# A change to a kernel

A Trainium2 kernel in raw Bass. Each change is traced through the code before it is run; then its result is given, and at the end why.

## The inputs

From the reference program:

~~~python
kernel_name = 'mk_perceiver_d2_seqx_r4_04de15'
~~~

The reference program's inputs, by name, type and shape:

~~~text
x: float32 [1, 256, 512]
ctx_2048: float32 [1, 4096, 512]
L0_xattn_ln_w: float32 [512]
L0_xattn_ln_b: float32 [512]
L0_xattn_wq: float32 [2048, 512]
L0_xattn_wq_scale: float32 []
L0_xattn_q_in_scale: float32 [512]
L0_xattn_wqx: float32 [2048, 512]
L0_xattn_wqx_scale: float32 []
L0_xattn_qx_in_scale: float32 [512]
L0_xattn_wk: float32 [1024, 512]
L0_xattn_wk_scale: float32 []
L0_xattn_k_in_scale: float32 [512]
L0_xattn_wv: float32 [1024, 512]
L0_xattn_wv_scale: float32 []
L0_xattn_v_in_scale: float32 [512]
L0_xattn_w_kv_x: float32 [2048, 512]
L0_xattn_qln_w: float32 [128]
L0_xattn_qln_b: float32 [128]
L0_xattn_kln_w: float32 [128]
L0_xattn_kln_b: float32 [128]
L0_xattn_qxln_w: float32 [128]
L0_xattn_qxln_b: float32 [128]
L0_xattn_kxln_w: float32 [128]
L0_xattn_kxln_b: float32 [128]
L0_xattn_wproj: float32 [512, 4096]
L0_xattn_proj_w_scale: float32 []
L0_xattn_proj_in_scale: float32 []
L0_xattn_proj_smooth: float32 [4096]
L0_attn_W_Q: float32 [16, 128, 512]
L0_attn_W_K: float32 [16, 128, 512]
L0_attn_W_V: float32 [16, 128, 512]
L0_attn_W_O: float32 [16, 512, 128]
L0_ffn_gate_w: float32 [2048, 512]
L0_ffn_up_w: float32 [2048, 512]
L0_ffn_down_w: float32 [512, 2048]
L1_xattn_Wq: float32 [512, 512]
L1_xattn_bq: float32 [512]
L1_xattn_Wkv: float32 [512, 1024]
L1_xattn_bkv: float32 [1024]
L1_xattn_Wp: float32 [512, 512]
L1_xattn_bp: float32 [512]
L1_attn_wq: float32 [2048, 512]
L1_attn_wk: float32 [512, 512]
L1_attn_wv: float32 [512, 512]
L1_attn_wo: float32 [512, 2048]
L1_ffn_gate_w: float32 [32, 512]
L1_ffn_w_gate_up: float32 [32, 512, 704]
L1_ffn_w_down: float32 [32, 352, 512]
L1_ffn_ws_gate_up: float32 [512, 1408]
L1_ffn_ws_down: float32 [704, 512]
~~~

## The kernel

This version passes the check below. Parts that the changes do not touch are left out, as marked.

~~~python
from contextlib import ExitStack
import concourse.bass as bass
import numpy as np
from concourse import mybir
F32 = mybir.dt.float32
BF16 = mybir.dt.bfloat16
U8 = mybir.dt.uint8
U16 = mybir.dt.uint16
U32 = mybir.dt.uint32
ALU = mybir.AluOpType
ACT = mybir.ActivationFunctionType
AX = mybir.AxisListType
P = 128
# ... lines 14 to 16 left out
KC = DM // P
D = 128
# ... lines 19 to 45 left out
    def sb(self, name, shape, dt=F32):
        return self.memory.enter_context(self.nc.sbuf_tensor(f"{self.name}_{name}", shape, dt))
# ... lines 48 to 57 left out
class Chain:
# ... lines 59 to 64 left out
    def settle(self, ins):
        self.after(ins)
        self.n += 1
        self.eng.sem_inc(self.sem, 1)
def fp8_round(dve, link, y, power, shifted, out):
# ... lines 70 to 72 left out
    link(dve.tensor_tensor(out, shifted, power, ALU.subtract))
def layernorm_stage(nc, name, C, x, xT, xn=None, second=None):
    with Stage(nc, name) as st:
        keep = xn if xn is not None else st.sb("xn", [P, NT, DM])
# ... lines 77 to 83 left out
        rounds = 2 if second is not None else 1
        with nc.Block() as block:
            @block.vector
            def _(dve):
                link = Chain(dve, s_dve).after
                for r in range(rounds):
# ... lines 90 to 96 left out
                    for t in range(NT):
                        link(dve.tensor_scalar(keep[:, t, :], src[:, t, :], mv[:, t, 0:1], rstd[:, t:t + 1],
                                               ALU.subtract, ALU.mult))
                dve.nop().then_inc(s_norm, 1)
                dve.wait_ge(s_tp, 1)
                for kc in range(KC):
                    src = tp[kc // 2][:, kc % 2, :]
                    if second is None:
# ... lines 105 to 121 left out
def self_attention_stage(nc, C, qT, kT, v, inv_smooth, cat):
    scale = D**-0.5
    with Stage(nc, "self") as st:
        q = [st.sb(f"q{e}", [P, 2, TOK]) for e in range(2)]
        k = [st.sb(f"k{e}", [P, TOK]) for e in range(2)]
        val = [st.sb(f"val{e}", [P, NT, D]) for e in range(2)]
# ... lines 128 to 133 left out
        scaled = [st.sb(f"scaled_out{e}", [P, 2, TOK]) for e in range(2)]
# ... lines 135 to 139 left out
        with nc.Block() as block:
            @block.gpsimd
            def _(pool):
                with pool.Fori(0, NG // 2) as i:
                    for e in range(2):
                        pool.wait_ge(s_out, i * 4 + (2 * e + 2))
                        pool.sem_inc(s_free, 1)
# ... lines 147 to 149 left out
                        pool.tensor_copy(val[e][:, :, :], v[:, :, bass.ds(i * (2 * D) + e * D, D)]).then_inc(s_in, 1)
            @block.tensor
            def _(pe):
                pe.sem_inc(s_out, 4)
                pe.sem_inc(s_tp, 4)
# ... lines 155 to 183 left out
            def _(act):
                act.sem_inc(s_exp, 8)
                act.sem_inc(s_pt, 4)
                with act.Fori(0, NG // 2) as i:
                    for n in range(4):
# ... lines 189 to 191 left out
                        for t in range(NT):
                            act.activation(prob[n][:, t, :], scores[n][:, t, :], ACT.Exp, bias=shift[:, n, t:t + 1],
                                           scale=scale, accum_out=total[:, n, t:t + 1]).then_inc(s_exp, 1)
# ... lines 195 to 199 left out
            def _(dve):
                PER = 4 * 3 + 2 * 2
                dve.sem_inc(s_norm, 4)
                dve.sem_inc(s_put, 2)
                with dve.Fori(0, NG // 2) as i:
                    chain = Chain(dve, s_dve, i * PER)
                    link = chain.after
                    for n in range(4):
                        dve.wait_ge(s_sc, i * 4 + (n + 1))
                        link(dve.tensor_reduce(peak[:, n, :], scores[n][:, :, :], AX.X, ALU.max))
                        dve.tensor_scalar(shift[:, n, :], peak[:, n, :], -scale, None, ALU.mult).then_inc(s_sh, 1)
# ... lines 211 to 216 left out
                    for e in range(2):
                        heads = bass.ds(i * 4 + 2 * e, 2)
                        dve.wait_ge(s_out, i * 4 + (2 * e + 6))
                        link(dve.tensor_tensor(scaled[e][:, :, :], out[e][:, :, :],
                                               inv_smooth[:, heads].unsqueeze(2).to_broadcast([P, 2, TOK]), ALU.mult))
                        link(dve.tensor_scalar(cat[:, heads, :], scaled[e][:, :, :], FP8_MAX, -FP8_MAX, ALU.min, ALU.max))
                        dve.sem_inc(s_put, 1)
                    assert chain.n == PER, chain.n
def wide_cross_attention_stage(nc, C, ctxT, s_ctx, wkv_dram, q_dram, vecs, inv_smooth, cat):
    scale = D**-0.5
# ... lines 227 to 231 left out
    with Stage(nc, "wide") as st:
        w = [st.sb(f"w{i}", [P, KC, 2 * D]) for i in range(2)]
        q = st.sb("q", [P, COLS])
        keys = [st.sb(f"keys{i}", [P, 4, D]) for i in range(2)]
        keysT = st.sb("keysT", [P, 4, P])
        values = [st.sb(f"values{i}", [P, 4, D]) for i in range(VR)]
# ... lines 238 to 250 left out
        a = [st.ps(f"a{i}", [P, 2, 2 * D]) for i in range(2)]
# ... lines 252 to 261 left out
        with nc.Block() as block:
# ... lines 263 to 272 left out
            def _(pool):
# ... lines 274 to 276 left out
                for m in range(N):
# ... lines 278 to 291 left out
                    pool.sem_inc(s_sum, 1)
# ... lines 293 to 376 left out
            def _(act):
                def keep(n, h):
# ... lines 379 to 384 left out
                    act.copy(keys[n % 2][:, 2 * h:2 * h + 2, :], a[h][:, :, :D])
                    act.copy(values[n % VR][:, 2 * h:2 * h + 2, :], a[h][:, :, D:]).then_inc(s_kv, 1)
# ... lines 387 to 395 left out
                def exponential(m):
                    act.wait_ge(s_sub, m + 1)
                    act.activation(s[m % SR][:, :, :], s[m % SR][:, :, :], ACT.Exp, scale=scale).then_inc(s_exp, 1)
                def keep_turned(n):
# ... lines 400 to 402 left out
                    act.activation(keysT[:, :, :], b[:, :, :], ACT.Identity, bias=vecs[:, 7:8], scale=vecs[:, 6:7]).then_inc(s_kt, 1)
# ... lines 404 to 418 left out
            def _(dve):
# ... lines 420 to 429 left out
                def normalise(n):
                    dve.wait_ge(s_std, n + 1)
                    link(dve.reciprocal(rstd[:, :], std[:, :]))
                    for j in range(4):
                        row = keys[n % 2][:, j, :]
                        ins = dve.tensor_scalar(row, row, mv[:, j, 0:1], rstd[:, j:j + 1], ALU.subtract, ALU.mult)
                    ins.then_inc(s_kn, 1)
                def maximum(n):
# ... lines 438 to 446 left out
                    dve.sem_inc(s_top, 1)
# ... lines 448 to 450 left out
                def keep_peak(g):
                    dve.wait_ge(s_row, g + 1)
                    link(dve.tensor_copy(peak_rows[:, :], f[:, :, :].rearrange("p a b -> p (a b)")))
                    dve.sem_inc(s_pr, 1)
                def shift(m):
                    dve.tensor_tensor(s[m % SR][:, :, :], s[m % SR][:, :, :],
                                      peak_rows[:, :].unsqueeze(1).to_broadcast([P, 4, COLS]), ALU.subtract).then_inc(s_sub, 1)
                def put(g, piece):
# ... lines 459 to 463 left out
                    elif piece == 1:
                        dve.wait_ge(s_o, QPG * (g + 1))
                        link(dve.tensor_tensor(out[:, :], out[:, :], o[g % 2][:, :], ALU.mult))
                        dve.sem_inc(s_put, 1)
# ... lines 468 to 474 left out
                def add(m):
# ... lines 476 to 483 left out
                    dve.sem_inc(s_half, 1)
# ... lines 485 to 506 left out
def fp8_output_stage(nc, cat, w_dram, wscale, x):
    CH = 4
    NCH = 2 * NH // CH
    NRAW, NSPLIT = 3, 4
    with Stage(nc, "oproj") as st:
# ... lines 512 to 514 left out
        raw = [st.sb(f"raw{i}", [P, CH, DM]) for i in range(NRAW)]
        hi = [st.sb(f"hi{i}", [P, CH, DM], F32R) for i in range(NSPLIT)]
        lo = [st.sb(f"lo{i}", [P, CH, DM], F32R) for i in range(NSPLIT)]
        acc = [st.ps(f"acc{t}", [P, DM]) for t in range(NT)]
        s_raw = [st.sem(f"raw_loaded{i}") for i in range(NRAW)]
        s_q, s_mm, s_hi, s_lo, s_dve = (st.sem(n) for n in ("rounded", "products", "high", "low", "dve"))
        with nc.Block() as block:
            @block.sync
            def _(sp):
                for c in range(NCH):
                    if c >= NRAW:
                        sp.wait_ge(s_lo, c - NRAW + 1)
                    sp.dma_start(raw[c % NRAW][:, :, :], w_dram[c]).then_inc(s_raw[c % NRAW], 16)
            @block.scalar
            def _(act):
                for c in range(NCH // 2, NCH):
                    act.copy(lhs[:, CH * c:CH * (c + 1), :], cat[:, CH * c:CH * (c + 1), :]).then_inc(s_q, 1)
                for c in range(NCH):
                    act.wait_ge(s_raw[c % NRAW], 16 * (c // NRAW + 1))
                    if c >= NSPLIT:
                        act.wait_ge(s_mm, c - NSPLIT + 1)
                    act.copy(hi[c % NSPLIT][:, :, :], raw[c % NRAW][:, :, :]).then_inc(s_hi, 1)
            @block.vector
            def _(dve):
                link = Chain(dve, s_dve).after
                for c in range(NCH):
# ... lines 541 to 545 left out
                    link(dve.tensor_tensor(lo[c % NSPLIT][:, :, :], raw[c % NRAW][:, :, :], hi[c % NSPLIT][:, :, :].bitcast(F32),
                                           ALU.subtract))
                    dve.sem_inc(s_lo, 1)
# ... lines 549 to 553 left out
            def _(pe):
                pe.wait_ge(s_q, NCH // 2)
                for c in range(NCH):
                    pe.wait_ge(s_lo, c + 1)
                    for j in range(CH):
                        for t in range(NT):
                            pe.matmul(acc[t][:, :], lhs[:, CH * c + j, t * P:(t + 1) * P], hi[c % NSPLIT][:, j, :],
                                      start=(c == 0 and j == 0), stop=False)
                            mm = pe.matmul(acc[t][:, :], lhs[:, CH * c + j, t * P:(t + 1) * P], lo[c % NSPLIT][:, j, :],
                                           start=False, stop=(c == NCH - 1 and j == CH - 1))
                    mm.then_inc(s_mm, 1)
def mx_dequantise(dve, link, src, stat, power, shifted, out):
    NB = DM // 32
    def blocks(a):
# ... lines 568 to 570 left out
    link(dve.tensor_reduce(stat[:, 0, :], blocks(src), AX.X, ALU.max, apply_absolute_value=True))
    link(dve.tensor_scalar(stat[:, 1, :], stat[:, 0, :], 1.0 / FP8_MAX, 1e-30, ALU.mult, ALU.max))
    link(dve.reciprocal(stat[:, 2, :], stat[:, 1, :]))
    link(dve.tensor_tensor(blocks(shifted), blocks(src), spread(stat[:, 2, :]), ALU.mult))
    link(dve.tensor_scalar(power.bitcast(U32), shifted.bitcast(U32), 0x7F800000, None, ALU.bitwise_and))
    link(dve.tensor_scalar(power, power, FP8_LEAST_NORMAL, ROUND_FP8, ALU.max, ALU.mult))
    if out is None:
        return dve.tensor_tensor(shifted, shifted, power, ALU.add)
    link(dve.tensor_tensor(shifted, shifted, power, ALU.add))
    link(dve.tensor_tensor(shifted, shifted, power, ALU.subtract))
    return dve.tensor_tensor(blocks(out), blocks(shifted), spread(stat[:, 1, :]), ALU.mult)
FFN_UNITS = 48
def causal_attention_stage(nc, C, xT, A, x, ffn_weights):
    scale = D**-0.5
# ... lines 585 to 589 left out
    with Stage(nc, "causal") as st:
        raw = [st.sb(f"raw{e}", [P, DM]) for e in range(2)]
# ... lines 592 to 596 left out
        wqkv = [st.sb(f"wqkv{e}", [P, 3, KC, 2 * D]) for e in range(2)]
# ... lines 598 to 600 left out
        v = st.sb("v", [P, NT, 2, D])
# ... lines 602 to 616 left out
        s_raw = [st.sem(f"unit_loaded{e}") for e in range(2)]
# ... lines 618 to 621 left out
        with nc.Block() as block:
            @block.sync
            def _(sp):
                with sp.Fori(0, NP // 2) as i:
                    for e in range(2):
# ... lines 627 to 631 left out
                        for n in range(UP):
                            sp.wait_ge(s_q, i * (2 * UP) + (e * UP + n + 1))
                            sp.dma_start(raw[n % 2][:, :], A["ffn_units"][bass.ds(i * (2 * UP) + (e * UP + n), 1)]
                                         .rearrange("a p n -> (a p) n")).then_inc(s_raw[n % 2], 16)
            @block.gpsimd
            def _(pool):
# ... lines 638 to 643 left out
                pool.sem_inc(s_deq, 2)
                with pool.Fori(0, NP // 2) as i:
                    for e in range(2):
                        for n in range(UP):
# ... lines 648 to 650 left out
                            pool.tensor_tensor(sh, sh, power[n % 2][:, :], ALU.subtract).then_inc(s_less, 1)
# ... lines 652 to 658 left out
            def _(pe):
                pe.sem_inc(s_acc, 2)
                pe.sem_inc(s_tp, TC)
# ... lines 662 to 665 left out
                with pe.Fori(0, NP // 2) as i:
                    for e in range(2):
# ... lines 668 to 677 left out
                        for j in range(3):
                            m = 3 * e + j
                            pe.wait_ge(s_pc, i * 6 + (m + 1))
                            for u in range(2):
                                for kc in range(KC):
                                    if j < 2:
                                        mm = pe.matmul(pp[m % 2][:, u, :], wqkv[e][:, j, kc, u * D:(u + 1) * D], xT[:, kc, :],
# ... lines 685 to 725 left out
            def _(act):
                act.sem_inc(s_pc, 2)
                act.sem_inc(s_pt, 1)
# ... lines 729 to 753 left out
            def _(dve):
                for started in (s_ms, s_z):
                    dve.sem_inc(started, 1)
                PER = 6 + UP * 6
                dve.wait_ge(s_mk, 3)
                dve.sem_inc(s_q, 2)
                with dve.Fori(0, NP // 2) as i:
                    for e in range(2):
                        chain = Chain(dve, s_dve, i * (2 * PER) + e * PER)
                        link = chain.after
                        def unit(n):
                            dve.wait_ge(s_raw[n % 2], i * (16 * UP) + (16 * (e * UP // 2 + n // 2 + 1)))
                            dve.wait_ge(s_deq, i * (2 * UP) + (e * UP + n + 1))
                            mx_dequantise(dve, link, raw[n % 2][:, :], stat[n % 2], power[n % 2][:, :], shifted[n % 2][:, :], None) \
# ... lines 768 to 770 left out
                        for u in range(2):
# ... lines 772 to 774 left out
                            dve.scalar_tensor_tensor(out=masked[u][:, :, :], in0=sc[u][:, :, :], scalar=scale,
# ... lines 776 to 795 left out
def ffn_stage(nc, C, xn, weights, x):
    NF = 4
    with Stage(nc, "ffn") as st:
# ... lines 799 to 813 left out
        with nc.Block() as block:
# ... lines 815 to 834 left out
            def _(act):
# ... lines 836 to 841 left out
                for n, (f, t) in enumerate(steps):
# ... lines 843 to 845 left out
                    act.activation(e_neg[n % 2][:, :], gate[n % 2][:, :], ACT.Exp, scale=-1.0).then_inc(s_e, 1)
# ... lines 847 to 899 left out
def int8_round(dve, link, src, stat, tmp):
    nb = stat.shape[2]
    def blocks(a):
# ... lines 903 to 905 left out
    link(dve.tensor_reduce(stat[:, 0, :], blocks(src), AX.X, ALU.max, apply_absolute_value=True))
    link(dve.tensor_scalar(stat[:, 1, :], stat[:, 0, :], 1.0 / 127.0, 1e-8, ALU.mult, ALU.max))
    link(dve.reciprocal(stat[:, 2, :], stat[:, 1, :]))
    link(dve.tensor_tensor(blocks(tmp), blocks(src), spread(stat[:, 2, :]), ALU.mult))
    link(dve.tensor_scalar(tmp, tmp, -127.0, ROUND_INT, ALU.max, ALU.add))
    return lambda out: dve.tensor_scalar(out, tmp, ROUND_INT + 127.0, ROUND_INT, ALU.min, ALU.subtract)
def int8_queries_stage(nc, C, w, bias, s_in, xT, qrows, qscale):
    HD = 32
    with Stage(nc, "xq") as st:
# ... lines 915 to 920 left out
        with nc.Block() as block:
# ... lines 922 to 936 left out
            def _(dve):
                link = Chain(dve, s_dve).after
                dve.wait_ge(s_in, 32)
                for t in range(NT):
# ... lines 941 to 948 left out
                    dve.sem_inc(s_q, 1)
# ... lines 950 to 964 left out
def int8_cross_attention_stage(nc, C, A, ctxT, s_ctx, qrows, qscale, outT):
    HD, HC, CC = 32, 4, 4
    NS = SC // 512
    LN255 = float(np.log(255.0))
    with Stage(nc, "int8") as st:
# ... lines 970 to 973 left out
        q = st.sb("q", [P, HC, TOK], BF16)
        qs = st.sb("qs", [P, NT, HC])
        vT = st.sb("vT", [P, SC])
        values = st.sb("values", [P, NCT, P], BF16)
        keys = st.sb("keys", [P, HC, SC], BF16)
# ... lines 979 to 982 left out
        parts = [st.sb(f"parts{i}", [P, 4, HC, 3, HD], BF16) for i in range(KD)]
        stat = st.sb("stat", [P, 3, 4 * HC])
# ... lines 985 to 992 left out
        shift = st.sb("shift", [P, 2 * HC])
        totals = st.sb("totals", [P, 2 * HC, NS])
        total = st.sb("total", [P, 2 * HC])
        pscale = st.sb("pscale", [P, 2 * HC])
# ... lines 997 to 1005 left out
        NU = 2 * HC
# ... lines 1007 to 1022 left out
        for j in range(NS):
            order += values_steps(HC - 1, j)
# ... lines 1025 to 1036 left out
        names = ("staged a_done a_act a_dve b_done b_act b_dve v_int k_float k_parts peak scale "
# ... lines 1038 to 1048 left out
        with nc.Block() as block:
# ... lines 1050 to 1067 left out
            def _(pool):
                for started in (s_kp,):
                    pool.sem_inc(started, 1)
# ... lines 1071 to 1074 left out
                with pool.Fori(0, CC) as c:
                    pool.wait_ge(s_put, c + 1)
                    pool.tensor_copy(q[:, :, :], qrows[:, bass.ds(c * HC, HC), :]).then_inc(s_in, 1)
                    pool.tensor_copy(qs[:, :, :], qscale[:, :, bass.ds(c * HC, HC)]).then_inc(s_in, 1)
# ... lines 1079 to 1082 left out
                    for n in range(NS + 1):
                        if n < NS:
                            pool.wait_ge(s_hi, c * NS + n + 1)
                            pool.wait_ge(s_kp, c * NS + max(n - KD + 1, 0) + 1)
                            pool.tensor_tensor(heads(rest[n % KD]), heads(kf[n % KD]), part(n, 0), ALU.subtract).then_inc(s_rest, 1)
                        if n >= 1:
                            pool.wait_ge(s_mid, c * NS + n)
                            pool.tensor_tensor(part(n - 1, 2), heads(rest[(n - 1) % KD]), part(n - 1, 1), ALU.subtract) \
                                .then_inc(s_kp, 1)
            @block.tensor
            def _(pe):
                for started in (s_b,):
                    pe.sem_inc(started, 1)
# ... lines 1096 to 1104 left out
                def chunk(c, more):
                    def a_free(n):
                        who = ring_a.before(n)
                        if who is None:
# ... lines 1109 to 1113 left out
                    def b_free(n):
                        who = ring_b.before(n)
                        if who is None:
# ... lines 1117 to 1153 left out
                    pe.sem_inc(s_free, 1)
                    pe.wait_ge(s_in, c * 2 + 2)
                    for step in order:
# ... lines 1157 to 1185 left out
                        else:
# ... lines 1187 to 1192 left out
                            if j == 0:
                                pe.wait_ge(s_sumc, c * HC + h + 1)
# ... lines 1195 to 1203 left out
                    for h in range(HC):
                        pe.wait_ge(s_sc, c * HC + h + 1)
# ... lines 1206 to 1209 left out
                    for h in range(HC):
                        pe.wait_ge(s_sumc, c * HC + h + 2)
# ... lines 1212 to 1219 left out
            def _(act):
                for started in (s_ba, s_aa):
                    act.sem_inc(started, 1)
# ... lines 1223 to 1227 left out
                def chunk(c, more):
# ... lines 1229 to 1253 left out
                    for step in order:
# ... lines 1255 to 1257 left out
                        if what == "second":
# ... lines 1259 to 1264 left out
                            act.activation(prob[u % 4][:, j * 512:(j + 1) * 512], a[n % 4][:, :], ACT.Exp,
                                           bias=shift[:, u:u + 1], scale=qs[:, u % 2, u // 2:u // 2 + 1],
# ... lines 1267 to 1275 left out
            def _(dve):
                for started in (s_put, s_bd):
                    dve.sem_inc(started, 1)
                dve.sem_inc(s_sumc, 1)
                VALUE_LINKS = 4 + 4 * 3
                PER = 1 + NS * 6 + NU + HC * 2 + 3 + VALUE_LINKS
# ... lines 1282 to 1286 left out
                def quantise(c, piece, link):
# ... lines 1288 to 1296 left out
                    link(dve.tensor_scalar(vq[:, cols], vT[:, cols], ROUND_INT, None, ALU.subtract))
                    if piece == 4:
                        dve.sem_inc(s_vq, 1)
                def keep_sums(c, h):
                    dve.wait_ge(s_sum, c * HC + h + 1)
                    dve.tensor_copy(part_out[h], sums[:, :]).then_inc(s_sumc, 1)
                def chunk(c, more):
# ... lines 1304 to 1307 left out
                    for n in range(NS):
# ... lines 1309 to 1318 left out
                        link(dve.scalar_tensor_tensor(out=in_blocks, in0=in_blocks, scalar=ROUND_INT,
                                                      in1=stat[:, 1, :].unsqueeze(2).to_broadcast([P, 4 * HC, 32]),
                                                      op0=ALU.subtract, op1=ALU.mult))
                        dve.sem_inc(s_kf, 1)
                    dve.sem_inc(s_free, 1)
# ... lines 1324 to 1352 left out
                    keep_sums(c, HC - 1)
# ... lines 1354 to 1358 left out
                    dve.sem_inc(s_put, 1)
# ... lines 1360 to 1395 left out
        def sb(name, shape, dt=F32):
            return memory.enter_context(nc.sbuf_tensor(name, shape, dt))
# ... lines 1398 to 1423 left out
def decay_attention_stage(nc, C, xT, A, x):
    HG = DECAY_HEADS_PER_GROUP
    NGR = NH // HG
    with Stage(nc, "decay") as st:
        wq = st.sb("wq", [P, KC, HG * D])
        wkv = st.sb("wkv", [P, KC, 2 * D])
# ... lines 1430 to 1434 left out
        raw = [st.sb(f"raw{i}", [P, TOK]) for i in range(2)]
# ... lines 1436 to 1439 left out
        val = st.sb("val", [P, NT, D])
# ... lines 1441 to 1448 left out
        names = "zero proj raw rot rotated scores decayed out z acc val dve"
        (s_zero, s_p, s_raw, s_rot, s_rd, s_s, s_sd, s_o, s_z, s_acc, s_v, s_dve) = (st.sem(n) for n in names.split())
        NX = HG + 1
        with nc.Block() as block:
# ... lines 1453 to 1467 left out
            def _(pe):
                for started in (s_p, s_acc, s_s, s_o):
                    pe.sem_inc(started, 1)
# ... lines 1471 to 1474 left out
                with pe.Fori(0, NGR) as g:
                    pe.wait_ge(s_w, g * 32 + 32)
                    def project(n):
                        pe.wait_ge(s_raw, g * NX + max(n - 1, 0) + 1)
                        for kc in range(KC):
                            lhs = wkv[:, kc, 0:D] if n == 0 else wq[:, kc, (n - 1) * D:n * D]
                            mm = pe.matmul(pq[n % 2][:, :], lhs, xT[:, kc, :], start=(kc == 0), stop=(kc == KC - 1))
                        mm.then_inc(s_p, 1)
                    def rotate(n):
                        pe.wait_ge(s_raw, g * NX + n + 1 + 1)
                        pe.wait_ge(s_rd, g * NX + n + 1)
                        pe.matmul(pr[:, :], perm[:, :], raw[n % 2][:, :], start=True, stop=True).then_inc(s_rot, 1)
                    def values():
                        pe.wait_ge(s_sd, g * HG + 1)
                        for t in range(NT):
                            for kc in range(KC):
                                mm = pe.matmul(psc[1][:, t, 0:D], xT[:, kc, t * P:(t + 1) * P], wkv[:, kc, D:],
# ... lines 1492 to 1541 left out
            def _(act):
                for started in (s_raw, s_z):
                    act.sem_inc(started, 1)
                with act.Fori(0, NGR) as g:
                    def keep(n):
                        act.wait_ge(s_p, g * NX + n + 1 + 1)
                        act.wait_ge(s_rd, g * NX + max(n - 1, 0) + 1)
                        act.copy(raw[n % 2][:, :], pq[n % 2][:, :]).then_inc(s_raw, 1)
# ... lines 1550 to 1556 left out
                    act.copy(val[:, :, :], psc[1][:, :, 0:D]).then_inc(s_v, 1)
# ... lines 1558 to 1565 left out
            def _(dve):
                for started in (s_rd, s_sd):
                    dve.sem_inc(started, 1)
                PER = NX
                dve.wait_ge(s_c, 32)
                with dve.Fori(0, NGR) as g:
                    chain = Chain(dve, s_dve, g * PER)
                    link = chain.after
                    def rotate(n):
                        dve.wait_ge(s_raw, g * NX + n + 1 + 1)
                        dve.tensor_tensor(cosp[n % 2][:, :], raw[n % 2][:, :], rope[:, 0, :], ALU.mult)
# ... lines 1577 to 1609 left out
def experts_stage(nc, C, A, x, out):
# ... lines 1611 to 1614 left out
    with Stage(nc, "moe") as st:
        gw = st.sb("gw", [P, KC, NE])
        earlier = st.sb("earlier", [P, 2, P])
        before = st.sb("before", [P, NE, NE])
# ... lines 1619 to 1657 left out
        py = st.ps("py", [P, DM])
# ... lines 1659 to 1669 left out
        names = ("tables loaded_tables var std normed turned xT high low logits top shifted exp positions slots coefs picks "
# ... lines 1671 to 1677 left out
        with nc.Block() as block:
# ... lines 1679 to 1713 left out
            def _(pool):
# ... lines 1715 to 1718 left out
                pool.tensor_tensor(xlo[:, :, :], xn[:, :, :], xhi[:, :, :].bitcast(F32), ALU.subtract).then_inc(s_xlo, 1)
# ... lines 1720 to 1830 left out
            def _(act):
# ... lines 1832 to 1837 left out
                def keep_shared(n):
                    e, f0, m = TILES[n]
                    act.wait_ge(s_sgu, n + 1)
                    act.activation(shid[n][0:m, :], sgu[n % 4][0:m, 0, :], ACT.Exp, scale=-1.0)
# ... lines 1842 to 1848 left out
                def exponential(e):
# ... lines 1850 to 1852 left out
                    act.activation(sig[e % 2][:, :, :], gate[e % 2], ACT.Exp, scale=-1.0).then_inc(s_sig, 1)
                def high(e):
# ... lines 1855 to 1858 left out
                    act.activation(yhi[e % 2][:, :], py[0:CAP, :], ACT.Copy, scale=coef[e % 2][:, 0:1]).then_inc(s_yh, 1)
# ... lines 1860 to 1875 left out
            def _(dve):
# ... lines 1877 to 1883 left out
                for t in range(NT):
                    ins = dve.tensor_scalar(xn[:, t, :], x[:, t, :], mv[:, t, 0:1], rstd[:, t:t + 1], ALU.subtract, ALU.mult)
# ... lines 1886 to 1891 left out
                def chosen(values, n, limit, dst):
# ... lines 1893 to 1899 left out
                    link(dve.tensor_tensor(rows[:, :, 0:n], rows[:, :, 0:n], cols[:, :, 0:n], ALU.subtract))
# ... lines 1901 to 1910 left out
                dve.sem_inc(s_top, 1)
                dve.tensor_tensor(logits[:, :, :], logits[:, :, :], peak[:, :].unsqueeze(2).to_broadcast([P, NT, NE]),
                                  ALU.subtract).then_inc(s_sh, 1)
# ... lines 1914 to 1916 left out
                link(dve.scalar_tensor_tensor(out=slot[:, :, :], in0=ppos, scalar=NO_SLOT, in1=valid[:, :, :],
                                              op0=ALU.subtract, op1=ALU.mult))
# ... lines 1919 to 1932 left out
                for t in range(NT):
                    pairs = table[:, t, P:].rearrange("p (e z) -> p e z", z=2)
                    link(dve.tensor_copy(pairs[:, :, 0], prob[:, t, :]))
                    ins = dve.tensor_tensor(pairs[:, :, 1], prob[:, t, :], pairs[:, :, 0].bitcast(F32), ALU.subtract)
# ... lines 1937 to 1952 left out
                def low(e):
                    dve.wait_ge(s_yh, e + 1)
                    dve.scalar_tensor_tensor(out=ylo[e % 2][:, :], in0=py[0:CAP, :], scalar=coef[e % 2][:, 0:1],
                                             in1=yhi[e % 2][:, :].bitcast(F32), op0=ALU.mult, op1=ALU.subtract).then_inc(s_yl, 1)
                hidden(0)
                for e in range(NE):
# ... lines 1959 to 1963 left out
                    low(e)
# ... lines 1965 to 1973 left out
def arrange(inputs):
# ... lines 1975 to 1986 left out
    A["in_scales"] = np.stack([columns(x[n + k + "_in_scale"]) for k in ("q", "qx", "k", "v")], 1)
# ... lines 1988 to 1991 left out
    for k in ("wq", "wqx", "wk", "wv"):
        A[k] = turned(x[n + k], 512)
    kv = x[n + "w_kv_x"].reshape(2, NG, D, KC, P)
    A["wkvx"] = kv.transpose(1, 4, 3, 0, 2).reshape(NG, P, KC, 2 * D)
    A["wproj"] = x[n + "wproj"].reshape(DM, 8, 4, P).transpose(1, 3, 2, 0)
    w = np.stack([x["L0_attn_W_" + k] for k in "QKV"])
    A["wqkv0"] = w.reshape(3, NH // 2, 2 * D, KC, P).transpose(1, 4, 0, 3, 2)
    A["wo0"] = x["L0_attn_W_O"].reshape(NH // 2, 2, DM, D).transpose(0, 3, 1, 2)
    gate_up = np.concatenate([x["L0_ffn_gate_w"], x["L0_ffn_up_w"]], 0).reshape(32, P, DM)
    down = x["L0_ffn_down_w"].reshape(4, P, 4, DM).transpose(2, 0, 1, 3).reshape(16, P, DM)
    A["ffn_units"] = np.concatenate([gate_up, down], 0)
    A["x_wq"] = x["L1_xattn_Wq"].reshape(KC, P, DM).transpose(1, 0, 2)
    A["x_bq"] = everywhere(x["L1_xattn_bq"])
    A["x_wkv"] = x["L1_xattn_Wkv"].reshape(KC, P, 2, 4, P).transpose(3, 1, 0, 2, 4).reshape(4, P, KC, 2 * P)
    bkv = x["L1_xattn_bkv"].reshape(2, 4, P)
    A["x_bk"] = np.broadcast_to(bkv[0][:, None, :], (4, P, P))
    A["x_bv"] = bkv[1][:, :, None]
    A["x_wp"] = x["L1_xattn_Wp"].reshape(KC, P, DM).transpose(1, 0, 2)
    A["x_bp"] = everywhere(x["L1_xattn_bp"])
    A["d_wq"] = turned(x["L1_attn_wq"], 512)
    A["d_wkv"] = np.concatenate([turned(x["L1_attn_wk"], D), turned(x["L1_attn_wv"], D)], 3)
    A["d_wo"] = x["L1_attn_wo"].reshape(DM, 4, 4, D).transpose(1, 3, 2, 0)
    A["m_gate"] = x["L1_ffn_gate_w"].reshape(NE, KC, P).transpose(2, 1, 0)
    ws = x["L1_ffn_ws_gate_up"].reshape(DM, 2, 2, EI).transpose(2, 0, 1, 3).reshape(2, DM, 2 * EI)
    A["m_gu"] = np.concatenate([x["L1_ffn_w_gate_up"], ws], 0).reshape(NEA, KC, P, 2 * EI).transpose(0, 2, 1, 3)
    down = np.concatenate([x["L1_ffn_w_down"], x["L1_ffn_ws_down"].reshape(2, EI, DM)], 0)
    A["m_down_a"] = down[:, 0:2 * P].reshape(NEA, 2, P, DM).transpose(0, 2, 1, 3)
    A["m_down_b"] = down[:, 2 * P:]
    A.update(constants())
    return {k: np.ascontiguousarray(v) for k, v in A.items()}
def constants():
    C = {}
    inv_freq = 1.0 / 10000.0 ** (np.arange(0, D, 2, dtype=np.float32) / np.float32(D))
    freq = np.arange(TOK, dtype=np.float32)[:, None] * inv_freq[None, :].astype(np.float32)
    turn = np.concatenate([freq, freq], 1).T
    C["rope"] = np.stack([np.cos(turn), np.sin(turn)], 1).astype(np.float32)
    perm = np.zeros((P, P), np.float32)
    half = np.arange(P // 2)
    perm[half + P // 2, half] = -1.0
    perm[half, half + P // 2] = 1.0
    C["perm"] = perm
    i = np.arange(TOK)
    lam = 2.0 ** (-8.0 * np.arange(1, NH + 1) / NH)
    gap = i[None, :] - i[:, None]
    decay = np.where(gap >= 0, np.exp(-lam[:, None, None] * np.maximum(gap, 0)), 0.0).astype(np.float32)
    C["decay"] = decay.reshape(4, 4, NT, P, TOK).transpose(0, 3, 1, 2, 4)
    r = np.arange(P)
    C["earlier"] = np.stack([(r[:, None] < r[None, :]).astype(np.float32), np.ones((P, P), np.float32)], 1)
    e = np.arange(NE)
    C["before"] = np.broadcast_to((e[None, :] < e[:, None]).astype(np.float32), (P, NE, NE))
    order = [np.arange(n) for n in (EG, NE)]
    limits = [k - 0.5 - (n - 1 - i) for k, n, i in zip((TOPG, TOPK), (EG, NE), order)]
    C["limits"] = np.broadcast_to(np.concatenate(limits).astype(np.float32), (P, EG + NE))
    return C
def front_stage(nc, C, A, x, W, scales_of, qT, q_dram, kT, v):
    ln2, in_scales, scales, wscale, vecs, smooth, inv_smooth = scales_of
    HC = 4
    NRAW, NSPLIT, NMM = 3, 4, 4
    with Stage(nc, "front") as st:
        qxT = st.sb("qxT", [P, NH, TOK])
        blocks = [(k, A[name][i], ln, dst, i)
                  for k, name, n, ln, dst in ((0, "wq", 4, (0, 1), qT), (1, "wqx", 4, (4, 5), qxT), (2, "wk", 2, (2, 3), kT),
# ... lines 2054 to 2064 stand in the diff
        mv0 = st.sb("row_mv", [P, NT, 2])
        veps0 = st.sb("row_veps", [P, NT])
        std0 = st.sb("row_std", [P, NT])
        rstd0 = st.sb("row_rstd", [P, NT])
        inv = st.sb("inv", [P, 4, KC])
        y = st.sb("y", [P, 4, KC, TOK], BF16)
        power = st.sb("power", [P, KC * TOK], BF16)
        shifted = st.sb("shifted", [P, KC * TOK])
        quantised = st.sb("quantised", [P, 4, KC, TOK], F32R)
        eps_of = st.sb("eps_of", [P, 4])
        stats = [st.sb(f"stats{i}", [P, HC, 6]) for i in range(2)]
        mv = [st.sb(f"mv{i}", [P, HC, 2]) for i in range(2)]
        std = [st.sb(f"std{i}", [P, HC]) for i in range(2)]
        rstd = [st.sb(f"rstd{i}", [P, HC]) for i in range(2)]
        norm = [st.sb(f"norm{i}", [P, HC, D]) for i in range(2)]
        mmp = [st.ps(f"mmp{i}", [P, HC, D]) for i in range(NMM)]
        tp = [st.ps(f"tp{i}", [P, HC, D]) for i in range(4)]
        s_x, s_scale, s_vec = st.sem("x_loaded"), st.sem("in_scales_loaded"), st.sem("vectors_loaded")
        s_raw = [st.sem(f"raw_loaded{i}") for i in range(NRAW)]
        names = ("identity var0 std0 norm0 turned0 lnT inverse divided quantised high low_dve low_pool eps "
                 "products var std norm turned put stored dve pool")
        (s_id, s_var0, s_std0, s_norm0, s_tp0, s_lnT, s_inv, s_y, s_q, s_hi, s_lod, s_lop, s_eps,
         s_mm, s_var, s_std, s_norm, s_tp, s_put, s_st, s_dve, s_pool) = (st.sem(n) for n in names.split())
        def split(b):
            return ring[b % NSPLIT][:, 0, :, :], ring[b % NSPLIT][:, 1, :, :]
        def step_tile(s):
            return mmp[s % NMM], tp[s % 4]
        with nc.Block() as block:
            @block.sync
            def _(sp):
                sp.dma_start(x[:, :, :], A["x"]).then_inc(s_x, 16)
                sp.dma_start(in_scales[:, :, :], A["in_scales"]).then_inc(s_scale, 16)
                def load(b):
                    if b >= NRAW:
                        sp.wait_ge(s_hi, b - NRAW + 1)
                        sp.wait_ge(s_lod, b - NRAW + 1)
                        sp.wait_ge(s_lop, b - NRAW + 1)
                    sp.dma_start(raw[b % NRAW][:, :, :], blocks[b][1]).then_inc(s_raw[b % NRAW], 16)
                load(0)
                sp.dma_start(ln2[:, :, :], A["ln2"]).then_inc(s_vec, 16)
                sp.dma_start(scales[:, :], A["scales"]).then_inc(s_vec, 16)
                sp.dma_start(vecs[:, :], A["head_vecs"]).then_inc(s_vec, 16)
                sp.dma_start(smooth[:, :], A["smooth"]).then_inc(s_vec, 16)
                def store(i):
                    sp.wait_ge(s_put, 2 * (4 + i) + 2)
                    sp.dma_start(q_dram[:, HC * i:HC * (i + 1), :], qxT[:, HC * i:HC * (i + 1), :]).then_inc(s_st, 16)
                for b in range(1, NBK):
                    load(b)
                    if b >= 9:
                        store(b - 9)
                store(3)
                sp.wait_ge(s_st, 64)
            @block.gpsimd
            def _(pool):
                link = Chain(pool, s_pool).after
                link(pool.memset(C["ident"][:, :], 0.0))
# ... lines 2121 to 2145 stand in the diff
                pe.wait_ge(s_norm0, 1)
                for kc in range(KC):
                    for t in range(NT):
                        mm = pe.transpose(tp[kc // 2][:, :, :].rearrange("p (k a) b -> p k (a b)", k=2)[:, kc % 2, t * P:(t + 1) * P],
                                          xn[:, t, kc * P:(kc + 1) * P], C["ident"][:, :])
                mm.then_inc(s_tp0, 1)
                def project(s):
                    b, t = s // 2, s % 2
                    k = blocks[b][0]
                    if t == 0:
                        pe.wait_ge(s_q, k + 1)
                        pe.wait_ge(s_hi, b + 1)
                        pe.wait_ge(s_lod, b + 1)
                        pe.wait_ge(s_lop, b + 1)
                    if s >= NMM:
                        pe.wait_ge(s_norm, min(s - NMM + 1, NLN))
                    for z, part in enumerate(split(b)):
                        for kc in range(KC):
                            mm = pe.matmul(mmp[s % NMM][:, :, :].rearrange("p a b -> p (a b)"),
                                           quantised[:, k, kc, t * P:(t + 1) * P], part[:, kc, :],
                                           start=(z == 0 and kc == 0), stop=(z == 1 and kc == KC - 1))
                    mm.then_inc(s_mm, 1)
                def turn(s):
                    pe.wait_ge(s_norm, s + 1)
                    if s >= 4:
                        pe.wait_ge(s_put, s - 3)
                    for h in range(HC):
                        mm = pe.transpose(tp[s % 4][:, h, :], norm[s % 2][:, h, :], C["ident"][:, :])
                    mm.then_inc(s_tp, 1)
                for s in range(2 * NBK):
                    project(s)
                    if 2 <= s < NLN + 2:
                        turn(s - 2)
            @block.scalar
            def _(act):
                def root0(r):
                    act.wait_ge(s_var0, r + 1)
                    act.activation(std0[:, :], veps0[:, :], ACT.Sqrt).then_inc(s_std0, 1)
                def high(b):
# ... lines 2185 to 2193 stand in the diff
                    if k == 0:
                        act.wait_ge(s_lnT, 1)
                        act.wait_ge(s_inv, 1)
                    for kc in range(KC):
                        ins = act.activation(y[:, k, kc, :], lnT[:, kc, :], ACT.Copy, scale=inv[:, k, kc:kc + 1])
                    ins.then_inc(s_y, 1)
                def root(s):
                    k = blocks[s // 2][0]
                    act.wait_ge(s_var, s + 1)
                    if s >= 2:
                        act.wait_ge(s_norm, s - 1)
                    act.activation(std[s % 2][:, :], mv[s % 2][:, :, 1], ACT.Sqrt, bias=eps_of[:, k:k + 1]).then_inc(s_std, 1)
                def put(s):
                    _, _, ln, dst, i = blocks[s // 2]
                    act.wait_ge(s_tp, s + 1)
                    act.activation(dst[:, 4 * i:4 * i + 4, s % 2 * P:(s % 2 + 1) * P], tp[s % 4][:, :, :], ACT.Identity,
                                   bias=vecs[:, ln[1]:ln[1] + 1], scale=vecs[:, ln[0]:ln[0] + 1]).then_inc(s_put, 1)
                act.wait_ge(s_scale, 16)
                root0(0)
                high(0)
                root0(1)
                high(1)
                divide(0)
                high(2)
                divide(1)
                divide(2)
                divide(3)
                high(3)
                act.wait_ge(s_vec, 64)
                act.wait_ge(s_eps, 1)
                for s in range(NLN):
                    root(s)
                    if s >= 2:
                        put(s - 2)
                    if s % 2 and NSPLIT + s // 2 < NBK:
                        high(NSPLIT + s // 2)
                for s in range(NLN, 2 * NBK):
                    k, _, _, dst, i = blocks[s // 2]
                    if s - 2 < NLN:
                        put(s - 2)
                    act.wait_ge(s_mm, s + 1)
                    act.activation(dst[:, s % 2, i * 512:(i + 1) * 512], mmp[s % NMM][:, :, :].rearrange("p a b -> p (a b)"),
                                   ACT.Copy, scale=scales[:, k:k + 1])
            @block.vector
            def _(dve):
                link = Chain(dve, s_dve).after
                def low(b):
                    hi, lo = split(b)
                    dve.wait_ge(s_hi, b + 1)
                    k = blocks[b][0]
                    for kc in DVE_KC[b]:
                        ins = dve.scalar_tensor_tensor(out=lo[:, kc, :], in0=raw[b % NRAW][:, kc, :], scalar=in_scales[:, k, kc:kc + 1],
                                                       in1=hi[:, kc, :].bitcast(F32), op0=ALU.mult, op1=ALU.subtract)
                    ins.then_inc(s_lod, 1)
                def quantise(k):
                    dve.wait_ge(s_y, k + 1)
                    flat = y[:, k, :, :].rearrange("p a b -> p (a b)")
                    link(dve.tensor_scalar(flat, flat, FP8_MAX, -FP8_MAX, ALU.min, ALU.max))
                    fp8_round(dve, link, flat, power[:, :], shifted[:, :], quantised[:, k, :, :].rearrange("p a b -> p (a b)"))
                    dve.sem_inc(s_q, 1)
                def measure(s):
# ... lines 2255 to 2257 left out
                    for h in range(HC):
                        ins = dve.bn_stats(stats[s % 2][:, h, :], mmp[s % NMM][:, h, :])
                    link(ins)
                    for h in range(HC):
                        ins = dve.bn_aggr(mv[s % 2][:, h, :], stats[s % 2][:, h, :])
                    ins.then_inc(s_var, 1)
                def normalise(s):
# ... lines 2265 to 2268 left out
                    for h in range(HC):
                        ins = dve.tensor_scalar(norm[s % 2][:, h, :], mmp[s % NMM][:, h, :], mv[s % 2][:, h, 0:1],
                                                rstd[s % 2][:, h:h + 1], ALU.subtract, ALU.mult)
                    ins.then_inc(s_norm, 1)
                dve.wait_ge(s_x, 16)
                for r in range(2):
# ... lines 2275 to 2279 left out
                    if r == 0:
                        dve.wait_ge(s_scale, 16)
                        dve.reciprocal(inv[:, :, :], in_scales[:, :, :]).then_inc(s_inv, 1)
                    else:
                        low(0)
                    dve.wait_ge(s_std0, r + 1)
                    link(dve.reciprocal(rstd0[:, :], std0[:, :]))
                    for t in range(NT):
                        link(dve.tensor_scalar(xn[:, t, :], src[:, t, :], mv0[:, t, 0:1], rstd0[:, t:t + 1],
                                               ALU.subtract, ALU.mult))
# ... lines 2290 to 2299 left out
                low(1)
                quantise(0)
                low(2)
                quantise(1)
                low(3)
                measure(0)
                for s in range(1, NLN):
# ... lines 2307 to 2310 left out
                    if s % 2 == 0 and 3 + s // 2 < NBK:
                        low(3 + s // 2)
                normalise(NLN - 1)
                dve.reciprocal(inv_smooth[:, :], smooth[:, :])
                dve.tensor_tensor(wscale[:, :], scales[:, 4:5], scales[:, 5:6], ALU.mult)
def build(nc, A, out):
    with ExitStack() as memory:
        def sb(name, shape, dt=F32):
            return memory.enter_context(nc.sbuf_tensor(name, shape, dt))
        x = sb("x_res", [P, NT, DM])
        ident = sb("ident", [P, P])
        ident16 = sb("ident16", [P, P], BF16)
        C = {"ident": ident, "ident16": ident16}
        with Stage(nc, "begin") as st:
            s_in, s_c = st.sem("loaded"), st.sem("constants")
            with nc.Block() as block:
                @block.sync
                def _(sp):
                    sp.dma_start(x[:, :, :], A["x"]).then_inc(s_in, 16)
                    sp.wait_ge(s_in, 16)
                @block.gpsimd
                def _(pool):
                    pool.memset(ident[:, :], 0.0).then_inc(s_c, 1)
                    pool.wait_ge(s_c, 1)
                    pool.affine_select(out=ident[:, :], in_=ident[:, :], compare_op=ALU.not_equal, fill=1.0, base=0,
                                       pattern=[[-1, P]], channel_multiplier=1).then_inc(s_c, 1)
                    pool.wait_ge(s_c, 2)
                    pool.tensor_copy(ident16[:, :], ident[:, :]).then_inc(s_c, 1)
        build_fp8_attention(nc, C, A, x)
        build_middle(nc, C, A, x)
        build_last(nc, C, A, x, out)
def build_fp8_attention(nc, C, A, x):
    with ExitStack() as memory:
        def sb(name, shape, dt=F32):
            return memory.enter_context(nc.sbuf_tensor(name, shape, dt))
        ln2 = sb("ln2", [P, 2, KC])
        in_scales = sb("in_scales", [P, 4, KC])
        scales = sb("scales", [P, 6])
        wscale = sb("wscale", [P, 1])
        vecs = sb("head_vecs", [P, 8])
        smooth = sb("smooth", [P, 2 * NH])
        inv_smooth = sb("inv_smooth", [P, 2 * NH])
        cat = sb("cat", [P, 2 * NH, TOK], BF16)
        s_ctx = nc.alloc_semaphore("ctx_loaded")
        q_dram = nc.dram_tensor("cross_queries", (P, NH, TOK), F32, kind="Internal").ap()
        with ExitStack() as cross:
            with ExitStack() as inner:
                def sbi(name, shape, dt=F32):
                    return inner.enter_context(nc.sbuf_tensor(name, shape, dt, side="right"))
                qT = sbi("qT", [P, NH, TOK])
                kT = sbi("kT", [P, NG, TOK])
                v = sbi("v", [P, NT, NG * D])
                front_stage(nc, C, A, x, A, (ln2, in_scales, scales, wscale, vecs, smooth, inv_smooth), qT, q_dram, kT, v)
                ctxT = cross.enter_context(nc.sbuf_tensor("ctxT", [P, KC, SC], F32))
                with Stage(nc, "ctx_load") as st:
                    with nc.Block() as block:
                        @block.sync
                        def _(sp):
                            for kc in range(KC):
                                sp.dma_start(ctxT[:, kc, :], A["ctxT"][:, kc, :]).then_inc(s_ctx, 16)
                self_attention_stage(nc, C, qT, kT, v, inv_smooth, cat)
            wide_cross_attention_stage(nc, C, ctxT, s_ctx, A["wkvx"], q_dram, vecs, inv_smooth, cat)
        fp8_output_stage(nc, cat, A["wproj"], wscale, x)
_OUT = "out_dram"
# ... lines 2375 to 2381 stand in the diff
    out = nc.dram_tensor(_OUT, (P, NT, DM), F32, kind="ExternalOutput").ap()
    build(nc, A, out)
    r = run_bass_kernel_spmd(nc, [{f"hbm_{k}": v for k, v in arrays.items()}], core_ids=[0])
    return np.ascontiguousarray(r.results[0][_OUT].transpose(1, 0, 2)).reshape(1, TOK, DM)
~~~

## The check

Each version is built for the chip and then run in the instruction-level simulator with its race detector on. The run must end, and the outputs must be finite and agree with the reference within bounds. A version can fail by a data race, a semaphore race, a deadlock, NaN or inf, wrong values, a read of memory that it has not written, or a refusal by the build. The simulator fills memory that was never written with NaN and refuses most reads of bytes that still belong to an earlier tile.

## Change 1, to the kernel above

~~~diff
--- before.py
+++ after.py
@@ -2054,11 +2054,11 @@
                                               (3, "wv", 2, None, v)) for i in range(n)]
         NBK = len(blocks)
         NLN = 2 * sum(b[2] is not None for b in blocks)
-        POOL_KC = [range(1, KC) if b[2] is not None else range(3, KC) for b in blocks]
-        DVE_KC = [range(0, 1) if b[2] is not None else range(0, 3) for b in blocks]
+        POOL_KC = [range(1, KC) if b[2] is not None else range(0) for b in blocks]
+        DVE_KC = [range(0, 1) if b[2] is not None else range(0, KC) for b in blocks]
         raw = [st.sb(f"raw{i}", [P, KC, HC * D]) for i in range(NRAW)]
         ring = [st.sb(f"split{i}", [P, 2, KC, HC * D], F32R) for i in range(NSPLIT)]
-        scaled = [st.sb(f"scaled{i}", [P, HC * D]) for i in range(2)]
+        scaled = [st.sb(f"scaled{i}", [P, KC - 1, HC * D]) for i in range(2)]
         xn = st.sb("xn", [P, NT, DM])
         lnT = st.sb("lnT", [P, KC, TOK])
         stats0 = st.sb("row_stats", [P, NT, 6])
@@ -2121,25 +2121,16 @@
                 link(pool.affine_select(out=C["ident"][:, :], in_=C["ident"][:, :], compare_op=ALU.not_equal, fill=1.0, base=0,
                                         pattern=[[-1, P]], channel_multiplier=1))
                 pool.tensor_copy(C["ident16"][:, :], C["ident"][:, :]).then_inc(s_id, 1)
-                pool.wait_ge(s_scale, 16)
-                todo = [(b, kc) for b in range(NBK) for kc in POOL_KC[b]]
-                def scale(n):
-                    b, kc = todo[n]
-                    if kc == POOL_KC[b][0]:
-                        pool.wait_ge(s_raw[b % NRAW], 16 * (b // NRAW + 1))
-                    k = blocks[b][0]
-                    return pool.tensor_scalar(scaled[n % 2][:, :], raw[b % NRAW][:, kc, :], in_scales[:, k, kc:kc + 1], None, ALU.mult)
-                def low(n):
-                    b, kc = todo[n]
+                for b in range(NBK):
                     hi, lo = split(b)
-                    if kc == POOL_KC[b][0]:
+                    if POOL_KC[b]:
                         pool.wait_ge(s_hi, b + 1)
-                    ins = pool.tensor_tensor(lo[:, kc, :], scaled[n % 2][:, :], hi[:, kc, :].bitcast(F32), ALU.subtract)
-                    if kc == POOL_KC[b][-1]:
+                    for kc in POOL_KC[b]:
+                        ins = pool.tensor_tensor(lo[:, kc, :], scaled[b % 2][:, kc - 1, :], hi[:, kc, :].bitcast(F32), ALU.subtract)
+                    if POOL_KC[b]:
                         ins.then_inc(s_lop, 1)
-                for n in range(len(todo)):
-                    link(scale(n))
-                    low(n)
+                    else:
+                        pool.sem_inc(s_lop, 1)
             @block.tensor
             def _(pe):
                 pe.wait_ge(s_id, 1)
@@ -2185,9 +2176,13 @@
                     act.wait_ge(s_raw[b % NRAW], 16 * (b // NRAW + 1))
                     if b >= NSPLIT:
                         act.wait_ge(s_mm, 2 * (b - NSPLIT) + 2)
+                    if b >= 2:
+                        act.wait_ge(s_lop, b - 1)
                     k = blocks[b][0]
                     hi, _ = split(b)
                     for kc in range(KC):
+                        if kc in POOL_KC[b]:
+                            act.activation(scaled[b % 2][:, kc - 1, :], raw[b % NRAW][:, kc, :], ACT.Copy, scale=in_scales[:, k, kc:kc + 1])
                         ins = act.activation(hi[:, kc, :], raw[b % NRAW][:, kc, :], ACT.Copy, scale=in_scales[:, k, kc:kc + 1])
                     ins.then_inc(s_hi, 1)
                 def divide(k):
@@ -2375,7 +2370,7 @@
 def kernel(**inputs):
     import concourse.bacc as bacc
     from concourse.bass_utils import run_bass_kernel_spmd
-    nc = bacc.Bacc("TRN2", target_bir_lowering=False, num_devices=1)
+    nc = bacc.Bacc("TRN2", target_bir_lowering=False, num_devices=1, dynamic_dma_scratch_size=8192)
     arrays = arrange(inputs)
     A = {k: nc.dram_tensor(f"hbm_{k}", v.shape, mybir.dt.from_np(v.dtype), kind="ExternalInput").ap()
          for k, v in arrays.items()}
~~~

### Trace

1. The hunks, in order.
 - `POOL_KC` and `DVE_KC`: for blocks without layernorm (`wv`), Pool's share becomes empty and DVE's becomes `range(0, KC)`. The others keep Pool 1..3, DVE 0.
 - `scaled`: two buffers grow from `[P, HC * D]` to `[P, KC - 1, HC * D]`.
 - Pool: the `s_scale` wait, the `s_raw` waits, the scaling and the `link(scale(n))` waits go. Per block there is one `s_hi` wait, three subtractions with the last doing `then_inc(s_lop, 1)`, or a bare `pool.sem_inc(s_lop, 1)`.
 - ACT `high(b)`: a new wait `s_lop >= b - 1` for b >= 2, and new writes to `scaled[b % 2]`.
 - `kernel`: `dynamic_dma_scratch_size=8192`.

2. Constants. `acc` is one matmul output `[P, DM]` and the old split was `range(3, KC)` with `HC * D` = 512, which fits DM = 512 and KC = 4. The blocks are wq 4, wqx 4, wk 2, wv 2, so NBK = 12. Blocks 0..9 have layernorm, so NLN = 20. Blocks 10 and 11 are `wv`.

3. Space. `scaled` was 2 * 512 * 4 = 4096 bytes per partition. It is now 2 * 3 * 512 * 4 = 12288, a growth of 8192. The Trainium skill's SBUF page gives a 16 KiB DMA-descriptor scratch by default. The option, read by its name, halves this and returns 8192 bytes. The growth is balanced exactly. No printed DMA is issued from Pool in this kernel, so a smaller software ring is not seen to matter; the omitted lines cannot be checked. Closed as far as the printed lines reach.

4. Operands of the new activations. The input is `raw[b % NRAW][:, kc, :]`, F32 SBUF. The output is `scaled[b % 2][:, kc - 1, :]`, F32 SBUF. The scale is `in_scales[:, k, kc:kc + 1]`, the same `[P, 1]` form as in the `hi` activation. Indices kc - 1 are 0, 1, 2, in range. Pool subtracts two SBUF operands into SBUF, which is legal. The multiplication by the scale keeps F32, so `lo` still holds the remainder of `hi`. `if POOL_KC[b]` on `range(0)` is false, so block 10 takes the `else` arm and the `[-1]` lookup is gone.

5. Does Pool read `scaled` before ACT has written it? For block 0, ACT writes kc 0 `hi`, then `scaled` 0 and `hi` 1, and so on, and the last `hi` (kc = 3) carries `s_hi`. Pool waits `s_hi >= 1`. ACT is a strict FIFO, and the increment rides on the last of the instructions, just as it has to cover `hi[0..2]`. Closed by `pool.wait_ge(s_hi, b + 1)`.

6. Does ACT overwrite `scaled` while Pool reads it? `high(2)` writes slot 0 after `s_lop >= 1`, that is block 0 done. `high(3)` waits 2 and writes slot 1, last read by block 1. `high(9)` waits 8, which stands for blocks 0..7, and slot 1 was last read by block 7. All these increments come from subtractions, provided nothing else has raised `s_lop` by then. Blocks 10 and 11 write no `scaled`. Pool cannot reach the block 10 arm before `s_hi >= 10`, which follows `high(9)`. Closed for `scaled`.

7. Is `raw` still protected? Pool no longer reads it. ACT's reads are covered by `s_hi` and DVE's by `s_lod` in `load(b)`. DVE's `low(10)` reads kc 0..3 after `s_hi >= 11`, which itself follows the raw load on ACT. `in_scales` on ACT is covered by `act.wait_ge(s_scale, 16)`. Closed.

8. Can the new ACT wait deadlock? `high(2)` needs block 0 from Pool, which needs `s_hi >= 1` from `high(0)` and the identity work. `high(3)` needs block 1. `high(4)` at s = 1 needs `s_mm >= 2` and `s_lop >= 3`; Pool's block 2 needs only `s_hi >= 3`. In the middle, `high(7)` needs `s_lop >= 6`, block 5, and `high(5)` was issued earlier. The last, `high(11)` at s = 15, needs 10. No wait in Pool's block loop depends on anything but `s_hi`. No cycle.

9. `lo` slot reuse: block 4 on slot 0 is written by Pool after `s_hi >= 5`, and `high(4)` waited `s_mm >= 2`, both tiles of block 0. For blocks 10 and 11 DVE writes all four kc with the same cover. Closed.

10. What does each value of `s_lop` mean at the tail? Pool's stream there is:
 - wait `s_hi >= 9`, three subtractions for block 8, the last raising `s_lop`;
 - wait `s_hi >= 10`, three subtractions for block 9, the last raising `s_lop`;
 - `pool.sem_inc(s_lop, 1)` for block 10;
 - `pool.sem_inc(s_lop, 1)` for block 11.
 Between block 9's last subtraction and the first bare increment there is no wait. The block 10 arm has no `s_hi` wait, since that stands under `if POOL_KC[b]`.

11. Does the bare increment wait for the subtraction? The Trainium skill's PSUM page separates engine instructions from sequencer-only ones, semaphore operations among the latter. It says the sequencer waits for earlier instructions to be dispatched, not completed, so a trailing increment is not a completion signal. The kernel agrees: `settle` calls `self.after(ins)` before `self.eng.sem_inc`, and `dve.sem_inc(s_lo, 1)` follows a `link(...)`. The new arm follows no such wait.

12. Numbers. With block 8 complete and block 9 in flight, `s_lop` is 9. The two bare increments take it to 11 at once, and block 9's completion later makes 12. PE's `project(18)` does `pe.wait_ge(s_lop, b + 1)` with b = 9, so 10. That is met by a bare increment while Pool still writes `lo` of ring slot 1. If block 8 is also in flight (`high(9)` demanded only 8), the value goes from 8 to 10, and `project(16)`'s wait for 9 is met as well.

13. Does another wait order block 9's write before `project(18)`? `s_hi >= 10` comes from ACT, before Pool begins. `s_lod >= 10` comes from DVE. The `s_norm` wait comes from DVE on matmuls of earlier blocks. `high(11)` waits `s_lop >= 10`, the same ambiguous count. Nothing printed ties Pool's block 9 completion to PE except that count. Time may separate them in practice, but no order does. The suspicion holds.

14. Before the change the last blocks raised `s_lop` with `ins.then_inc(s_lop, 1)` on a real subtraction, after that block's own `s_hi` wait, so every unit arrived by completion on one engine. Mixed increments are new here.

15. Weighing. Space, `scaled`, `raw` and the ring slots close, and no cycle exists. The fault is the bare `pool.sem_inc(s_lop, 1)` beside in-flight completions on the same semaphore: the waits for 9 and 10 can be met by different increments. The mixed increments are issued on every schedule and are met before any unordered read of `lo` by PE, so a semaphore race is forecast ahead of a data race on `lo`. Wrong values are unlikely, as PE reaches block 9 late.

Verdict before the run: it fails with a semaphore race (chance of passing: 22 in 100).

### Result

The version failed with a semaphore race.

~~~text
SemaphoreRace: Activation (I-773) waits for semaphore $118 front_low_pool >= 9, which can be met by Pool (I-190) (incremented it to 9) and also by Pool (I-195) (incremented it to 11), Pool (I-196) (incremented it to 12): on hardware the wait may pass after either.
~~~

## Trying a fix

Steps 10 to 12 found this: Activation's wait for `s_lop` >= 9 counts I-190, but Pool's bare increments I-195 and I-196 are not ordered after it. The `else` arm must first await earlier completions, leaving consumers' thresholds unchanged.

~~~diff
--- before.py
+++ after.py
@@ -2131,4 +2131,5 @@
                         ins.then_inc(s_lop, 1)
                     else:
+                        pool.wait_ge(s_lop, b)
                         pool.sem_inc(s_lop, 1)
             @block.tensor
~~~

At block 10 Pool waits for 10, which only the completions of blocks 0 to 9 can supply, so both bare increments follow every completion that an earlier wait counts. Block 11 waits for 11, supplied by block 10's increment. Totals stay 12 and memory is unchanged. The new wait hangs only if block 9 never completes, and that work needs only `s_hi` >= 10. A second fault behind the first is the main remaining risk, and a small one. Chance of passing: 90 in 100.

The patched version passed the check.

The run confirms that the build and the race detector accept the ordered increments and that the outputs agree; the patched version was not run on a chip. The patch cures the fault. It gives up no printed overlap: Pool has no later subtraction, and `project(20)` already follows `project(18)`, which waits for 10. The wait in block 11 is not needed on its own, since block 10's wait stands before both bare increments.

## Why change 1 failed

Deciding rule: an increment that a wait did not count, but that can stand in for one that it counted, is safe only when it is ordered after the wait or after the increments that the wait counted. A sequencer increment waits only for dispatch of earlier work, not completion (the Trainium skill's PSUM page). Before the change `ins.then_inc(s_lop, 1)` kept every unit in completion order.

A chip is exposed too: PE's waits for 9 and 10 can pass while Pool still writes `lo`. The ACT wait named, in `high(10)`, protects no `scaled` write, so harm there is nil. No run showed wrong values through PE.

The trace in hindsight. The forecast was right, and by the right cause. Steps 10 to 12 decided it and hold. The message names ACT's wait for 9 in `high(10)`; step 12 named PE's waits for 9 and 10, and step 13 named ACT's wait for 10 in `high(11)`, the same ambiguity at neighbouring places. Step 3's space balance rested on reading the scratch option by its name; the patched version, which keeps the buffers and the option, settles that the build fits. Step 2's DM and KC were inferred, since DM's own line is left out. The possible unordered read of `lo` is absent from the patched version, where the bare increments wait for block 9's completion.

To carry over. When a change empties one engine's share for some blocks and keeps a semaphore's count with a bare `sem_inc`, check that each bare increment is ordered after the completions that the lower waits count, for example by a wait for them on the same engine, or after those lower waits themselves. Otherwise the bare increments can meet the lower counts.
